# A change to a kernel

A Trainium2 kernel in raw Bass. Each change is traced through the code before it is run; then its result is given, and at the end why.

## The inputs

From the reference program:

~~~python
kernel_name = 'mk_seq_preln_d4_jaxref_r8_07a5ff'
~~~

The reference program's inputs, by name, type and shape:

~~~text
L0_attn_x: float32 [16, 256, 128]
L0_attn_Wqkv: float32 [384, 128]
L0_attn_Wproj: float32 [128, 128]
L0_attn_bproj: float32 [128]
L0_ffn_w_gate: int32 [384, 128]
L0_ffn_w_up: int32 [384, 128]
L0_ffn_w_down: int32 [128, 384]
L1_attn_Wqkv: float32 [128, 384]
L1_attn_bqkv: float32 [384]
L1_attn_Wout: float32 [128, 128]
L1_attn_bout: float32 [128]
L1_ffn_router_w: float32 [16, 128]
L1_ffn_correction_bias: float32 [16]
L1_ffn_gate_w: float32 [16, 128, 32]
L1_ffn_up_w: float32 [16, 128, 32]
L1_ffn_down_w: float32 [16, 32, 128]
L1_ffn_shared_gate_w: float32 [256, 128]
L1_ffn_shared_up_w: float32 [256, 128]
L1_ffn_shared_down_w: float32 [128, 256]
L2_attn_in_proj_w: float32 [128, 128]
L2_attn_conv_w: float32 [128, 1, 4]
L2_attn_conv_b: float32 [128]
L2_attn_W_q: float32 [128, 128]
L2_attn_W_k: float32 [128, 128]
L2_attn_W_v: float32 [128, 128]
L2_attn_W_alpha: float32 [128, 128]
L2_attn_b_alpha: float32 [128]
L2_attn_W_beta: float32 [128, 128]
L2_attn_b_beta: float32 [128]
L2_attn_out_proj_w: float32 [128, 128]
L2_ffn_W1: float32 [512, 128]
L2_ffn_b1: float32 [512]
L2_ffn_W2: float32 [128, 512]
L2_ffn_b2: float32 [128]
L3_attn_Wr: float32 [128, 2]
L3_attn_br: float32 [2]
L3_attn_step_bias: float32 [3]
L3_attn_ln1_g: float32 [128]
L3_attn_ln1_b: float32 [128]
L3_attn_ln2_g: float32 [128]
L3_attn_ln2_b: float32 [128]
L3_attn_ls1: float32 [128]
L3_attn_ls2: float32 [128]
L3_attn_Wqkv: float32 [128, 384]
L3_attn_Wout: float32 [128, 128]
L3_attn_Wgate: float32 [128, 128]
L3_attn_Win_ssm: float32 [128, 256]
L3_attn_conv_w: float32 [128, 1, 4]
L3_attn_conv_b: float32 [128]
L3_attn_Wout_ssm: float32 [128, 128]
L3_attn_Wg: float32 [128, 8]
L3_attn_W1: float32 [8, 128, 256]
L3_attn_W2: float32 [8, 256, 128]
L3_attn_W3: float32 [8, 128, 256]
L3_ffn_router_kernel_DE: float32 [128, 8]
L3_ffn_kernel_gating_EDF: float32 [8, 128, 256]
L3_ffn_kernel_up_EDF: float32 [8, 128, 256]
L3_ffn_kernel_down_EFD: float32 [8, 256, 128]
~~~

## The kernel

This version passes the check below. Parts that the changes do not touch are left out, as marked.

~~~python
from contextlib import ExitStack
import numpy as np
import concourse.bass as bass
from concourse import mybir
F32 = mybir.dt.float32
F32R = mybir.dt.float32r
BF16 = mybir.dt.bfloat16
I32 = mybir.dt.int32
ALU = mybir.AluOpType
ACT = mybir.ActivationFunctionType
AX = mybir.AxisListType
P = 128
BATCH, T, C = 16, 256, 128
TILES = BATCH * T // P
BLK = 512
NBLK = BATCH * T // BLK
H, HD = 16, 8
LN_EPS = 1e-5
BIG = 1e30
ROWS, SORTED = BATCH * T, 2 * TILES + 7
# ... lines 21 to 40 left out
        self.sem, self.per, self.base = sem, per, base
    def at(self, it, k=None):
        return self.base + it * self.per + (self.per if k is None else k)
# ... lines 44 to 60 left out
        self.ps = ctx.enter_context(nc.psum_tensor("ps", [P, 8, 512], F32))
        self.X = self.sb("X", [P, TILES, C])
# ... lines 63 to 65 left out
        self.scr = self.sb("scr", [P, 4992])
# ... lines 67 to 71 left out
        at = 4096
# ... lines 73 to 86 left out
        self.xn = self.sb("xn", [P, 4, C])
        self.logits = self.sb("logits", [P, TILES, 16])
        self.combine = self.sb("combine", [P, TILES, 16])
        self.small = self.sb("small", [P, 512])
        self.arrive = {n: self.sem("arrive_" + n) for n in
                       ("x", "const", "mask", "l0", "wint", "l1a", "l1f", "l2a", "l2f", "l3a", "l3m", "l3f")}
# ... lines 93 to 100 left out
        found = {}
# ... lines 102 to 109 left out
        at, views = 0, {}
# ... lines 111 to 116 left out
        out, at = [], 0
        base = self.scr if base is None else base
# ... lines 119 to 134 left out
    def add_phase(self, **engines):
        self.phases.append(engines)
# ... lines 137 to 146 left out
    def __init__(self, k, tiles, bank, router=None, tail_t=None, scale=None, shift=None, src=None, natural=None):
        self.k, self.J, self.bank, self.router, self.tail_t = k, tiles, bank, router, tail_t
        self.scale, self.shift, self.src, self.natural = scale, shift, src, natural
# ... lines 150 to 176 left out
    def dve(self, dve, it):
        self.stats(dve, it)
        self.normalise(dve, it)
# ... lines 180 to 190 left out
        pool.tensor_copy(k.XT[:, bass.ts(it, self.J * P)], self.tail_t).then_inc(self.e["kept"].sem, 1)
    def pool(self, pool, it):
        self.pool_rstd(pool, it)
        if self.router is not None:
            self.pool_keep(pool, it)
    def pe(self, pe, it):
        k = self.k
        pe.wait_ge(self.e["xn_ready"].sem, self.e["xn_ready"].at(it))
        if begun(it):
            pe.wait_ge(self.e["xt_ready"].sem, self.e["xt_ready"].at(it - 1))
        for j in range(self.J):
            ins = pe.transpose(k.ps[:, self.bank, j * P:(j + 1) * P], self.out(it, j), k.w["const"]["ident"])
        ins.then_inc(self.e["turned"].sem, 1)
# ... lines 204 to 207 left out
            pe.wait_ge(self.e["logits_read"].sem, self.e["logits_read"].at(it - 1))
# ... lines 209 to 216 left out
        src = k.ps[:, self.bank, 0:self.J * P]
        if self.router is not None:
            if begun(it) and self.natural is None:
                act.wait_ge(self.e["kept"].sem, self.e["kept"].at(it - 1))
# ... lines 221 to 235 left out
        ins.then_inc(self.e["logits_read"].sem, 1)
def phase_setup(k):
    nc = k.nc
    ln = Norm(k, 4, 0)
# ... lines 240 to 247 left out
    def pool(pool):
        for name in PRIMED:
            pool.sem_inc(k.events[name][0], 1)
        pool.memset(k.neghalf[:, :], -0.5)
        pool.drain()
        over(pool, NBLK, lambda it: ln.pool(pool, it))
        pool.wait_ge(k.arrive["wint"], 16)
        pool.tensor_copy(k.wl0f, k.wint)
        pool.drain()
        pool.tensor_scalar(k.wl0f, k.wl0f, 1.0 / 127.0, None, ALU.mult)
        pool.drain()
    def dve(dve):
        dve.wait_ge(k.arrive["x"], 16)
        over(dve, NBLK, lambda it: ln.dve(dve, it))
        dve.wait_ge(k.arrive["const"], 16)
    def act(act):
        over(act, NBLK, lambda it: ln.act(act, it))
    def pe(pe):
        pe.wait_ge(k.arrive["const"], 16)
        over(pe, NBLK, lambda it: ln.pe(pe, it))
    k.add_phase(sp=sp, pool=pool, dve=dve, act=act, pe=pe)
def phase_linear_attention(k):
    nc, ps, w, cst = k.nc, k.ps, k.w["l0"], k.w["const"]
    e = k.signals(NBLK, bias_added=1, q_ready=1, kv_ready=1, q_read=1, k_read=1, v_ready=1, phq_ready=1, phk_ready=1,
                  prod_ready=1, bd_ready=1, out_ready=1, norm_ready=1, o_turned=1, oT_kept=1, proj_ready=1, proj_read=1)
    ln = Norm(k, 4, 6)
    eq, rq, ek, rk, phq, phk, vb, bd, den, o, oT = k.carve(
        (512,), (512,), (512,), (512,), (2, 512), (4, 128), (4, 129), (2, 144), (4, 16), (4, 128), (512,), base=k.scr2)
    ones_set = k.sem("ones_set")
    heads16 = cst["bd8"].rearrange("p (h d) -> p h d", d=8)[:, :, 0]
    def tl(it):
        return slice(4 * it, 4 * it + 4)
# ... lines 280 to 286 left out
    def pool(pool):
        pool.memset(vb[:, :, 128:129], 1.0).then_inc(ones_set, 1)
        pool.wait_ge(k.arrive["l0"], 16)
        for it in range(NBLK):
            pool.tensor_tensor(k.X[:, tl(it), :], k.X[:, tl(it), :], row4(w["bproj"]), ALU.add).then_inc(
                e["bias_added"].sem, 1)
        for it in range(NBLK):
            ln.pool(pool, it)
# ... lines 295 to 374 left out
    def dve(dve):
# ... lines 376 to 384 left out
        def blocks(b):
            wait(dve, "prod_ready", b)
            wait(dve, "out_ready", b - 1)
            both = ps[:, 3, :].rearrange("p (s c) -> p s c", s=2)
# ... lines 389 to 409 left out
            dve.drain().then_inc(e["proj_read"].sem, 1)
# ... lines 411 to 422 left out
    k.add_phase(pool=pool, pe=pe, act=act, dve=dve)
def phase_ffn(k, w, chunks, per_y, func=ACT.Silu, b1=None, comb_t=None, routed=0, comb=None, finish=None, ln=None,
              pre=None, store=None, consts=None, begin=None):
    nc, ps = k.nc, k.ps
# ... lines 427 to 432 left out
    gate, up, down = w
# ... lines 434 to 580 left out
    def pool(pool):
        if ln:
            over(pool, NBLK, lambda it: ln.pool(pool, it))
        if consts:
            consts.pool(pool)
    k.add_phase(pe=pe, act=act, dve=dve, pool=pool,
                **({"sp": store(e)} if store else {"sp": consts.sp} if consts else {}))
def tiles4(ap):
    return ap.rearrange("p (j c) -> p j c", c=P)
def row4(ap, n=4):
    return ap.rearrange("p (a c) -> p a c", a=1).broadcast_to([P, n, ap.shape[1]])
def pick_first_max(dve, v, code, work, picked):
    top, eq = work
# ... lines 594 to 608 left out
def spread_last(ap, m):
    return ap.rearrange("p (n a) -> p n a", a=1).broadcast_to([P, ap.shape[1], m])
def phase_route_groups(k, comb_t):
    nc, ps, cst, w = k.nc, k.ps, k.w["const"], k.w["l1f"]
    e = k.signals(1, bounded=1, score_exp=1, combined=1)
    t = k.signals(NBLK, staged=1, comb_turned=1, comb_kept=1)
    expn, score, sb, eq, picked, sel, top, gs, g1, g2, geq, stage = k.carve(
        (32, 16), (32, 16), (32, 16), (32, 16), (32, 16), (32, 16), (256,), (32, 4), (32, 4), (32, 4), (32, 4), (4, 16))
    def act(act):
        act.wait_ge(e["bounded"].sem, e["bounded"].at(0))
        act.activation(expn, expn, ACT.Exp, scale=-1.0).then_inc(e["score_exp"].sem, 1)
        def body(it):
            act.wait_ge(t["comb_turned"].sem, t["comb_turned"].at(it))
            act.activation(comb_t[0:16, bass.ts(it, BLK)], ps[0:16, 0, :], ACT.Copy).then_inc(t["comb_kept"].sem, 1)
        over(act, NBLK, body)
    def pe(pe):
        pe.wait_ge(e["combined"].sem, e["combined"].at(0))
        def body(it):
            pe.wait_ge(t["staged"].sem, t["staged"].at(it))
            if begun(it):
                pe.wait_ge(t["comb_kept"].sem, t["comb_kept"].at(it - 1))
            for j in range(4):
                ins = pe.transpose(ps[0:16, 0, j * P:(j + 1) * P], stage[:, j, :], cst["ident"])
            ins.then_inc(t["comb_turned"].sem, 1)
        over(pe, NBLK, body)
    def pool(pool):
        pool.wait_ge(e["combined"].sem, e["combined"].at(0))
        def body(it):
            if begun(it):
                pool.wait_ge(t["comb_turned"].sem, t["comb_turned"].at(it - 1))
            k.step(pool)
            pool.tensor_copy(stage, k.combine[:, bass.ts(it, 4), :]).then_inc(t["staged"].sem, 1)
        over(pool, NBLK, body)
# ... lines 642 to 683 left out
    k.add_phase(pe=pe, act=act, dve=dve, pool=pool)
# ... lines 685 to 695 left out
        (2, 4, 256), (2, 4, 256), (2, 4, 256), (2, 256), (2, 2, 4, 32), (2, 2, 128), base=k.scr_r))
class AttentionConstants:
    def __init__(self, k, name, w, biased, causal):
        self.k, self.name, self.w, self.biased, self.causal = k, name, w, biased, causal
# ... lines 700 to 714 left out
    def pool(self, pool):
        k, w, e = self.k, self.w, self.e
        Vp, ob, wqk, wo, rd, nf, bqk, bvc, qa, ka, split, mt, comb, sel = attention_buffers(k)
        vh = Vp.rearrange("p b a (h c) -> p b a h c", h=2)
        pool.wait_ge(k.arrive[self.name], 16)
# ... lines 720 to 724 left out
        for n, src in enumerate(("wq", "wk")):
# ... lines 726 to 740 left out
    def dve(self, dve):
        k, w = self.k, self.w
        bvc, sel = attention_buffers(k)[7], attention_buffers(k)[13]
        code, prod = k.carve((8,), (128,), base=k.scr2[:, 9400:9728])
        rows_of = lambda at: k.w["const"]["ident"][:, at:at + 100:33]
        dve.wait_ge(k.arrive["const"], 16)
# ... lines 747 to 749 left out
        dve.tensor_reduce(code[:, 4:5], k.w["const"]["ident"][:, 16:128:32], AX.X, ALU.add)
# ... lines 751 to 757 left out
        if self.biased:
            dve.wait_ge(k.arrive[self.name], 16)
            dve.tensor_tensor(prod, k.w["const"]["ident"], w["bv"], ALU.mult)
            dve.drain()
            dve.tensor_reduce(bvc, prod, AX.X, ALU.add)
        dve.drain()
def written_out(eng, n, body, late, stages):
    for it in range(n):
# ... lines 766 to 772 stand in the diff
                  heads_ready=1, heads_turned=1, heads_kept=1, proj_ready=1, proj_read=1)
    spread = k.signals(BATCH // 2, load_0=128, load_1=128, load_2=128, load_3=128)
    PT, on, oT, tmp = k.carve((2, 4, 512), (2, 128), (256,), (2, 128), base=k.scr)
# ... lines 776 to 784 stand in the diff
        return (b + 1, s - 1) if s else (b, 7)
# ... lines 786 to 799 left out
    def pool(pool):
        def combined(c, half):
# ... lines 802 to 808 left out
            n = nf[:, half, 0:3:2] if causal else nf[:, half, 0:2]
            four = n.rearrange("p q (a c) -> p q a c", a=1).broadcast_to([P, 2, 4, 8])
            pool.tensor_copy(comb[:, half, :, :, 0:8], four)
# ... lines 812 to 826 stand in the diff
        def turned_scores(b, s, turn):
            g, x, half, par = s // 2, s % 2, s // 4, b % 2
            pair = (2 * x, 2 * x + 1)
            if turn == 0:
                if s % 4 == 0:
                    pe.wait_ge(e["mt_kept"].sem, e["mt_kept"].at(b, half + 1))
# ... lines 833 to 884 left out
                    pe.wait_ge(e["v_kept"].sem, e["v_kept"].at(c))
# ... lines 886 to 897 left out
                pe.wait_ge(e["mt_kept"].sem, e["mt_kept"].at(c + 1, 2))
            if has(c - 1):
                pe.wait_ge(ln.e["logits_read"].sem, ln.e["logits_read"].at(c - 1))
# ... lines 901 to 910 left out
                pe.wait_ge(e["mt_kept"].sem, e["mt_kept"].at(c - 2, 1))
# ... lines 912 to 914 left out
                pe.wait_ge(e["v_kept"].sem, e["v_kept"].at(c - 2))
# ... lines 916 to 921 left out
        def turn_maxima(c, half):
# ... lines 923 to 928 left out
                pe.wait_ge(e["v_kept"].sem, e["v_kept"].at(c))
            else:
                if has(c - 2):
                    pe.wait_ge(e["proj_read"].sem, e["proj_read"].at(c - 2))
                if has(c - 1):
                    pe.wait_ge(e["mt_kept"].sem, e["mt_kept"].at(c - 1, 2))
                if has(c - 3):
                    pe.wait_ge(ln.e["logits_read"].sem, ln.e["logits_read"].at(c - 3))
# ... lines 937 to 952 left out
        def route(c):
            pe.wait_ge(ln.e["xt_ready"].sem, ln.e["xt_ready"].at(c))
            if has(c - 1):
                pe.wait_ge(ln.e["logits_read"].sem, ln.e["logits_read"].at(c - 1))
# ... lines 957 to 961 left out
        for b, s in steps:
# ... lines 963 to 982 left out
                project_values(b + 1)
# ... lines 984 to 994 stand in the diff
            act.wait_ge(e["st_ready"].sem, e["st_ready"].at(b, s + 1))
# ... lines 996 to 999 left out
            act.activation(PT[:, g % 2, 2 * x:2 * x + 2, :], ps[:, 4:6, :],
                           ACT.Exp).then_inc(e["prob_ready"].sem, 1)
# ... lines 1002 to 1009 left out
        def keep_maxima(c, half):
# ... lines 1011 to 1017 left out
            act.activation(mt[:, half, :], ps[:, 7, 0:256], ACT.Copy).then_inc(e["mt_kept"].sem, 1)
        def keep_values(c):
# ... lines 1020 to 1025 left out
            ins.then_inc(e["v_kept"].sem, 1)
# ... lines 1027 to 1040 left out
        def keep_logits(c):
            act.wait_ge(ln.e["logits_ready"].sem, ln.e["logits_ready"].at(c))
            n = ln.router.shape[1]
            act.activation(k.logits[:, 2 * c:2 * c + 2, 0:n], ps[:, 7, 256:256 + 2 * n].rearrange("p (j n) -> p j n", n=n),
                           ACT.Copy).then_inc(ln.e["logits_read"].sem, 1)
        for b, s in steps:
# ... lines 1047 to 1055 left out
                keep_maxima(b, 1)
            if s == 2 and has(b - 2):
# ... lines 1058 to 1068 stand in the diff
            dve.wait_ge(e["nat_ready"].sem, e["nat_ready"].at(c, p + 1))
            if p % 4 == 0 and has(c - 1):
                dve.wait_ge(e["comb_ready"].sem, e["comb_ready"].at(c - 1, half + 1))
            blocks = 4 if causal else 2
# ... lines 1073 to 1079 left out
        def low(c):
# ... lines 1081 to 1084 left out
            for n in range(2):
                dve.scalar_tensor_tensor(split[:, c % 2, 2 * n + 1, :], ps[:, 7, n * 256:n * 256 + 256], bqk[:, n:n + 1],
                                         split[:, c % 2, 2 * n, :].bitcast(F32), ALU.add,
                                         ALU.subtract).then_inc(e["qk_split"].sem, 1)
        def normalised(c):
# ... lines 1090 to 1095 left out
            for m in range(2):
                ins = dve.tensor_tensor(on.rearrange("p t (a m d) -> p m t a d", m=2, d=HD)[:, m],
                                        turned[:, 2 * m:2 * m + 2, :, 0, :],
# ... lines 1099 to 1107 stand in the diff
                normalised(b - 1)
            if s == 5 and has(b - 1):
                dve.wait_ge(e["proj_ready"].sem, e["proj_ready"].at(b - 1))
                finish(dve, b - 1, ps[:, 7, 0:256].rearrange("p (t c) -> p t c", c=P), tmp, e)
# ... lines 1112 to 1117 stand in the diff
    for n in range(1, 4):
        dve.drain()
# ... lines 1120 to 1123 left out
def phase_delta_inputs(k, qkv, alpha, beta, la, gam):
    nc, ps, cst, w = k.nc, k.ps, k.w["const"], k.w["l2a"]
# ... lines 1126 to 1133 left out
    def tl(it):
        return slice(4 * it, 4 * it + 4)
    def there(it):
        return 0 <= it < NBLK
    def wait(eng, name, it, n=None):
# ... lines 1139 to 1142 left out
    def pe(pe):
        pe.wait_ge(k.arrive["l2a"], 16)
# ... lines 1145 to 1218 left out
    def pool(pool):
        for it in range(NBLK):
            wait(pool, "norms_ready", it)
            wait(pool, "scaled", it - 1)
            pool.tensor_tensor(rn, n2, k.neghalf[:, 0:16], ALU.pow).then_inc(e["inverse_norms"].sem, 1)
    def dve(dve):
# ... lines 1225 to 1247 left out
        def scale(it):
# ... lines 1249 to 1267 left out
    k.add_phase(pe=pe, act=act, pool=pool, dve=dve)
def phase_delta_rule(k, qkv, beta, la, gam):
    nc, ps, cst, w = k.nc, k.ps, k.w["const"], k.w["l2a"]
# ... lines 1271 to 1276 left out
    ln = Norm(k, 4, 7)
    slu, ratio, fade, kqo = k.carve((8, 128), (8, 128), (8, 128), (2, 2, 384))
    tri, Y0, XY, T1, XTm, levels, first, eye, U, S, R, oT, wkt, dim = k.carve(
        (2, 8, 256), (8, 64), (2, 2, 4, 64), (8, 64), (8, 128), (5, 64), (64,), (64,), (4, 128), (2, 128), (2, 128),
        (512,), (2, 128), (2, 128), base=k.scr2)
# ... lines 1282 to 1292 left out
    def tl(it):
        return slice(4 * it, 4 * it + 4)
# ... lines 1295 to 1304 left out
    def wait(eng, name, it, n=None):
# ... lines 1306 to 1339 left out
    def pe(pe):
# ... lines 1341 to 1369 left out
        def small(out, left, right, start, pos, stop=False):
            return pe.matmul(out, left, right, start=start, stop=stop, tile_position=pos, skip_group_check=True)
        def low(it, un, a):
# ... lines 1373 to 1567 left out
            act.activation(chunk(U, c), tiles4(ps[:, 6 + c, 0:256]), ACT.Copy).then_inc(e[name + "kept"].sem, 1)
# ... lines 1569 to 1706 left out
    k.add_phase(pe=pe, act=act, dve=dve, pool=pool)
def phase_ternary(k, names):
    ps, cst, w = k.ps, k.w["const"], k.w["l2f"]
# ... lines 1710 to 1712 left out
    def pe(pe):
        for n in range(len(names)):
            pe.wait_ge(e["abs_rows"].sem, e["abs_rows"].at(n))
            pe.matmul(ps[:, 0, 2 * n:2 * n + 1], ones, part[:, n:n + 1], start=True, stop=True).then_inc(e["abs_sum"].sem, 1)
# ... lines 1717 to 1738 left out
    k.add_phase(pe=pe, dve=dve)
def phase_mix_inputs(k, xp, ssm, gate, wsum, rest):
    nc, ps, w, cst = k.nc, k.ps, k.w["l3a"], k.w["const"]
# ... lines 1742 to 1745 left out
    def pool(pool):
        def body(it):
            if begun(it):
                pool.wait_ge(e["nat_in"].sem, e["nat_in"].at(it - 1))
            k.step(pool)
            pool.tensor_copy(xs, k.XT[:, bass.ts(it, BLK)]).then_inc(e["xs_ready"].sem, 1)
        over(pool, NBLK, body)
# ... lines 1753 to 1772 left out
    def act(act):
        def body(it):
            act.wait_ge(e["xz_ready"].sem, e["xz_ready"].at(it))
            act.activation(zg, ps[:, 1, :], ACT.Sigmoid).then_inc(e["z_gate"].sem, 1)
            act.wait_ge(e["nat_in"].sem, e["nat_in"].at(it))
            if begun(it):
                act.wait_ge(e["gg_used"].sem, e["gg_used"].at(it - 1))
            act.activation(gg, tiles4(ps[:, 2, :]), ACT.Sigmoid).then_inc(e["g_gate"].sem, 1)
            act.wait_ge(e["conv_ready"].sem, e["conv_ready"].at(it))
            act.activation(sg, c, ACT.Sigmoid).then_inc(e["conv_gate"].sem, 1)
            act.wait_ge(e["r_biased"].sem, e["r_biased"].at(it))
            act.activation(r, r, ACT.Sigmoid).then_inc(e["r_kept"].sem, 1)
        over(act, NBLK, body)
# ... lines 1786 to 1828 left out
    k.add_phase(pe=pe, act=act, pool=pool, dve=dve)
class Dispatch:
    def __init__(self, k, rows, weights, soft, factor=None):
        self.k, self.rows, self.weights, self.soft, self.factor = k, rows, weights, soft, factor
        self.e = k.signals(NBLK, shifted=1, prob_exp=1, chosen=1, ranked=1, places=1, second_named=1,
                           **(dict(gap_ready=1, gap_exp=1) if soft else {}))
        self.sent = [k.signals(NBLK // 2, **{"scatter_%d" % n: 64})["scatter_%d" % n] for n in range(4)]
        self.kept = k.XT[:, 0:TILES * (P + 1)].rearrange("p (t c) -> p t c", c=P + 1)
        self.names = self.kept.bitcast(I32)[:, :, P:P + 1].rearrange("p t a -> p (t a)")
# ... lines 1838 to 1943 stand in the diff
        pe.matmul(out, k.w["const"]["upinc"], self.both.rearrange("p t n -> p (t n)"), start=True, stop=False,
                  skip_group_check=True)
        for t in range(4):
# ... lines 1947 to 1967 stand in the diff
        dve.tensor_copy(self.names[:, self.tl(b)], self.name[:, 1, self.tl(b)]).then_inc(self.e["second_named"].sem, 1)
    def send(self, pool, b, n):
        e = self.e
        name = "places" if n == 0 else "second_named"
        pool.wait_ge(e[name].sem, e[name].at(b))
        for t in range(4 * b, 4 * b + 4):
            pool.indirect_dma_start(self.rows, bass.IndirectOffsetOnAxis(ap=self.place[:, n, t:t + 1], axis=0),
                                    self.kept[:, t, :], None).then_inc(self.sent[2 * n + b % 2].sem, 16)
# ... lines 1976 to 2036 stand in the diff
    IN, OUT = 8, 4
# ... lines 2038 to 2048 left out
            eng.wait_ge(stores[j % 4].sem, stores[j % 4].at(j // 4))
    def arrived(eng, j):
# ... lines 2051 to 2056 stand in the diff
            landed(sp, j - IN)
            arrived(sp, j - 4)
            sp.dma_start(xin[:, j % IN, :], d.rows[bass.ds(row, P), :]).then_inc(loads[j % 4].sem, 16)
    def pe(pe):
        pe.wait_ge(arrive, 16)
# ... lines 2062 to 2065 left out
        def gate_up(j):
            wait(pe, "xt_ready", j)
            wait(pe, "kept", j)
# ... lines 2069 to 2089 left out
    def act(act):
        act.wait_ge(arrive, 16)
        def keep_weights(j):
            at = act.value_load(d.table[0:1, 0, j:j + 1], min_val=0, max_val=7 * 256)
            wait(act, "gu_ready", j - 2)
            act.activation(here[:, j % 2], gate_up_of[:, :, bass.ds(at, 256)], ACT.Copy).then_inc(e["kept"].sem, 1)
# ... lines 2096 to 2129 left out
    def pool(pool):
        for j in range(SORTED):
            wait(pool, "out_read", j)
            landed(pool, j - 4)
            pool.indirect_dma_start(results, bass.IndirectOffsetOnAxis(ap=names[:, j % IN, P:P + 1], axis=0),
                                    y[:, j % OUT, :], None).then_inc(stores[j % 4].sem, 16)
        for j in range(SORTED - OUT, SORTED):
            landed(pool, j)
    k.add_phase(sp=sp, pe=pe, act=act, dve=dve, pool=pool)
class Gathered:
    def __init__(self, k, results, weights, into):
        self.k, self.weights, self.into = k, weights, into
# ... lines 2142 to 2151 left out
    def dve(self, dve, b):
        dve.wait_ge(self.back[b % 2].sem, self.back[b % 2].at(b // 2))
        for n in range(2):
            for j in range(4):
                t = 4 * b + j
                ins = dve.scalar_tensor_tensor(self.into[:, t, :], self.y[:, b % 2, 4 * n + j, :],
                                               self.weights[:, n, t:t + 1], self.into[:, t, :], ALU.mult, ALU.add)
            if n == 0:
                dve.drain()
# ... lines 2161 to 2167 stand in the diff
    def dve(dve):
        d.prepare(dve)
        for b in range(NBLK + 2):
            if b < NBLK:
                g.dve(dve, b)
                ln.stats(dve, b)
# ... lines 2174 to 2189 stand in the diff
                ln.pe(pe, b)
                ln.pe_route(pe, b)
    def act(act):
        for b in range(NBLK + 1):
            if b:
# ... lines 2195 to 2200 stand in the diff
            if b < NBLK:
                ln.pool_rstd(pool, b)
            if 0 <= b - 1 < NBLK:
                d.send(pool, b - 1, 0)
            if 0 <= b - 2 < NBLK:
                d.send(pool, b - 2, 1)
        d.all_sent(pool)
    k.add_phase(sp=sp, dve=dve, pe=pe, act=act, pool=pool)
def phase_last_rows(k, g, out):
    def sp(sp):
        for b in range(NBLK + 2):
            if b < NBLK:
                g.sp(sp, b)
            if b >= 2:
                sp.wait_ge(g.e["rows_done"].sem, g.e["rows_done"].at(b - 2))
                tl = slice(4 * (b - 2), 4 * (b - 2) + 4)
                sp.dma_start(out[:, tl, :], k.X[:, tl, :]).then_inc(k.stored, 16)
        sp.wait_ge(k.stored, 16 * NBLK)
    def dve(dve):
        for b in range(NBLK):
            g.dve(dve, b)
    k.add_phase(sp=sp, dve=dve)
def eight_layers(nc, dram):
    with ExitStack() as ctx:
        k = Kernel(nc, ctx, dram)
        region = lambda at, n: k.region[:, at:at + n * TILES].rearrange("p (t c) -> p t c", t=TILES)
        X = k.X
        phase_setup(k)
        phase_linear_attention(k)
        def add_y(bias=None):
            def finish(dve, it, acc, tmp, e):
# ... lines 2232 to 2244 left out
        def add_attention(dve, it, y, tmp, e):
            dve.tensor_tensor(tmp, y, row4(k.w["l1a"]["bout"], 2), ALU.add).then_inc(e["proj_read"].sem, 1)
# ... lines 2247 to 2258 left out
        results = nc.dram_tensor("results", (2 * ROWS + 15 * P, P), F32, kind="Internal").ap()
        spare = k.logits.rearrange("p t c -> p (t c)")
        spare_made, spares = k.sem("spare_made"), k.sem("spares")
        def make_spare(dve):
            tmp = spare[:, 2 * P:2 * P + 32]
            dve.tensor_reduce(tmp[:, 0:1], k.w["const"]["low"], AX.X, ALU.add)
            dve.memset(spare[:, 0:P], 0.0)
            dve.tensor_scalar(tmp[:, 16:31], k.w["const"]["code16"][:, 0:15], -float(P), 16.0 * P + 2 * ROWS - 1, ALU.mult,
                              ALU.add)
# ... lines 2268 to 2272 left out
        def fill_tables(sp):
            sp.wait_ge(spare_made, 1)
            for rows in (rows_m, rows_f):
                tiles = rows.rearrange("(m p) c -> p m c", p=P)
                for n in range(15):
                    at, much = (TILES * n, TILES) if n < 8 else (TILES * 8 + n - 8, 1)
                    sp.dma_start(tiles[:, at:at + much, :], row4(spare[:, n:n + P + 1], much)).then_inc(spares, 16)
# ... lines 2280 to 2289 left out
        xp, ssm, gate = region(0, 128), region(4096, 128), region(8192, 128)
        def load_experts(sp):
            sp.wait_ge(spares, 16 * 30)
            sp.dma_start(k.wload["l3m"], dram["l3m"]).then_inc(k.arrive["l3m"], 16)
# ... lines 2294 to 2298 left out
        def blend(dve, it, y, tmp, e):
            tl = bass.ts(it, 2)
            dve.tensor_tensor(tmp, y, gate[:, tl, :], ALU.mult).then_inc(e["proj_read"].sem, 1)
# ... lines 2302 to 2308 left out
        wsum, ls2 = k.small[:, 320:352], w["ls2"]
# ... lines 2310 to 2312 left out
        both_of = lambda n: k.wload[n][:, first[n]:first[n] + 4096].rearrange("p (n c) -> p n c", n=2)
# ... lines 2314 to 2327 stand in the diff
        phase_sorted_experts(k, d, (both_of("l3f"), f["down"]), results, k.arrive["l3f"])
        phase_last_rows(k, Gathered(k, results, d.weights, X), dram["out"])
# ... lines 2330 to 2348 left out
    ln = Norm(k, 4, 7, scale=w["g1"], shift=w["be1"], src=lambda t: xp[:, t, :])
# ... lines 2350 to 2370 left out
    def pool(pool):
        def body(it):
            pool.wait_ge(first["var1_ready"].sem, first["var1_ready"].at(it))
            if begun(it):
                pool.wait_ge(ln.e["xn_ready"].sem, ln.e["xn_ready"].at(it - 1))
            pool.tensor_tensor(k.rstd[:, :], k.vare[:, :], k.neghalf[:, 0:4], ALU.pow).then_inc(first["rstd1_ready"].sem, 1)
            ln.pool(pool, it)
        over(pool, NBLK, body)
        consts.pool(pool)
    def act(act):
        act.wait_ge(k.arrive["l3a"], 16)
        over(act, NBLK, lambda it: ln.act(act, it))
    def pe(pe):
        over(pe, NBLK, lambda it: ln.pe(pe, it))
    k.add_phase(dve=dve, pool=pool, act=act, pe=pe, sp=consts.sp)
# ... lines 2386 to 2416 left out
def layout(x):
# ... lines 2418 to 2427 left out
    w["l1f"] = dict(router=g("L1_ffn_router_w").T, bias=rows(g("L1_ffn_correction_bias")),
                    gate=np.concatenate([flat(g("L1_ffn_gate_w")), g("L1_ffn_shared_gate_w").T], 1),
                    up=np.concatenate([flat(g("L1_ffn_up_w")), g("L1_ffn_shared_up_w").T], 1),
                    down=np.concatenate([chunked(g("L1_ffn_down_w").reshape(512, P)),
# ... lines 2432 to 2449 left out
    w["l3f"] = dict(router=g("L3_ffn_router_kernel_DE"), gate=flat(g("L3_ffn_kernel_gating_EDF")),
                    up=flat(g("L3_ffn_kernel_up_EDF")), down=chunked(g("L3_ffn_kernel_down_EFD").reshape(2048, P)))
# ... lines 2452 to 2471 left out
~~~

## The check

Each version is built for the chip and then run in the instruction-level simulator with its race detector on. The run must end, and the outputs must be finite and agree with the reference within bounds. A version can fail by a data race, a semaphore race, a deadlock, NaN or inf, wrong values, a read of memory that it has not written, or a refusal by the build. The simulator fills memory that was never written with NaN and refuses most reads of bytes that still belong to an earlier tile.

## Change 1, to the kernel above

~~~diff
--- before.py
+++ after.py
@@ -766,7 +766,7 @@
         body(it, (lambda stage: late(it - 1, stage)) if it else (lambda stage: None))
     for stage in range(stages):
         late(n - 1, stage)
-def phase_attention(k, name, w, biased, causal, finish, ln):
+def phase_attention(k, name, w, biased, causal, finish, ln, sort=None, spares=None):
     nc, ps, cst = k.nc, k.ps, k.w["const"]
     e = k.signals(BATCH, qk_ready=1, qk_high=2, qk_split=2, nat_ready=8, max_ready=8, max_joined=2, comb_ready=2, mt_turned=2,
                   mt_kept=2, st_ready=8, prob_ready=8, pv_done=4, v_ready=1, v_kept=1, o_kept=1, o_turned=1,
@@ -776,9 +776,12 @@
     Vp, ob, wqk, wo, rd, nf, bqk, bvc, qa, ka, split, mt, comb, sel = attention_buffers(k)
     vh = Vp.rearrange("p b a (h c) -> p b a h c", h=2)
     i100, mnat = k.mpack[:, 0:128], k.mpack[:, 128:640]
+    count = ps[:, 7, 0:40]
     steps = [(b, s) for b in range(-2, BATCH + 1) for s in range(8)]
     def has(c):
         return 0 <= c < BATCH
+    def routed(b):
+        return (b - 3) // 2 if sort and b >= 3 and b % 2 else None
     def here(c, half):
         return spread["load_%d" % (2 * (c % 2) + half)]
     def nat_of(b, s):
@@ -812,15 +815,24 @@
             pool.drain()
             pool.tensor_tensor(comb[:, half, :, :, 8:16], four, comb[:, half, :, :, 0:8].bitcast(F32),
                                ALU.subtract).then_inc(e["comb_ready"].sem, 1)
+        if sort:
+            pool.wait_ge(spares, 16 * 30)
         for b in range(-1, BATCH + 1):
             if has(b):
                 combined(b, 1)
+            if sort and b >= 4:
+                sort.send(pool, b // 2 - 2, b % 2)
             if has(b + 1):
                 combined(b + 1, 0)
             if has(b - 1):
                 ln.pool_rstd(pool, b - 1)
                 if ln.natural is None:
                     ln.pool_keep(pool, b - 1)
+        if sort:
+            sort.send(pool, NBLK - 1, 0)
+            sort.send(pool, NBLK - 2, 1)
+            sort.send(pool, NBLK - 1, 1)
+            sort.all_sent(pool)
     def pe(pe):
         pe.wait_ge(k.arrive["mask"], 16)
         pe.wait_ge(k.arrive["l1f"], 16)
@@ -984,11 +996,22 @@
             if s == 0 and has(b - 2):
                 if has(b):
                     pe.wait_ge(e["v_kept"].sem, e["v_kept"].at(b))
+                if sort and b >= 4 and b % 2 == 0:
+                    pe.wait_ge(sort.e["places"].sem, sort.e["places"].at(routed(b - 1)))
                 ln.pe(pe, b - 2)
+            if s == 7 and routed(b) is not None:
+                if has(b + 1):
+                    pe.wait_ge(e["mt_kept"].sem, e["mt_kept"].at(b + 1, 1))
+                pe.wait_ge(e["proj_read"].sem, e["proj_read"].at(b - 1))
+                sort.rank(pe, routed(b), count)
             if has(b if s > 1 else b - 1):
                 values(*((b, s // 2 - 1, s % 2) if s > 1 else (b - 1, 3, s)))
+        if sort:
+            pe.wait_ge(sort.e["places"].sem, sort.e["places"].at(NBLK - 2))
         ln.pe(pe, BATCH - 1)
         route(BATCH - 1)
+        if sort:
+            sort.rank(pe, NBLK - 1, count)
     def act(act):
         def exponentials(b, s):
             g, x = s // 2, s % 2
@@ -1058,11 +1081,15 @@
                 keep_logits(b - 2)
             if s == 4 and has(b - 1):
                 keep_heads(b - 1)
+            if s == 5 and routed(b) is not None:
+                sort.exps(act, routed(b))
             if s == 6 and has(b + 1):
                 keep_maxima(b + 1, 0)
                 keep_values(b + 1)
         ln.act(act, BATCH - 1)
         keep_logits(BATCH - 1)
+        if sort:
+            sort.exps(act, NBLK - 1)
     def dve(dve):
         def maxima(c, p):
             half, at = p // 4, 4 * ((p // 2) % 2) + 2 * (p % 2)
@@ -1099,9 +1126,19 @@
                                         rd[:, 2 * m:2 * m + 2, :].rearrange("p t (a u) -> p t a u", u=1).broadcast_to(
                                             [P, 2, 8, HD]), ALU.mult)
             ins.then_inc(e["heads_ready"].sem, 1)
+        if sort:
+            sort.prepare(dve)
         for b, s in steps:
             if has(nat_of(b, s)[0]):
                 maxima(*nat_of(b, s))
+            if s == 4 and routed(b) is not None:
+                dve.wait_ge(ln.e["logits_read"].sem, ln.e["logits_read"].at(b - 2))
+                sort.choose(dve, routed(b))
+            if s == 6 and sort and b >= 4 and b % 2 == 0:
+                sort.name_second(dve, b // 2 - 2)
+            if s == 7 and routed(b) is not None:
+                sort.places(dve, routed(b), count)
+                sort.weigh(dve, routed(b))
             if s == 1 and has(b + 2):
                 low(b + 2)
             if s == 3 and has(b - 1):
@@ -1112,6 +1149,13 @@
                 ln.stats(dve, b - 1)
             if s == 6 and has(b - 1):
                 ln.normalise(dve, b - 1)
+        if sort:
+            dve.wait_ge(ln.e["logits_read"].sem, ln.e["logits_read"].at(BATCH - 1))
+            sort.choose(dve, NBLK - 1)
+            sort.places(dve, NBLK - 1, count)
+            sort.weigh(dve, NBLK - 1)
+            sort.tables(dve, k.scr)
+            sort.name_second(dve, NBLK - 1)
     k.add_phase(pool=pool, pe=pe, act=act, dve=dve, sp=sp)
 def conv_taps(dve, c, x, cw, cb):
     dve.tensor_scalar(c, x, cw[:, 3:4], cb, ALU.mult, ALU.add)
@@ -1838,106 +1882,86 @@
         self.ones = k.combine.rearrange("p t c -> p (t c)")[:, 0:P]
         self.place = k.small.bitcast(I32)[:, 64:128].rearrange("p (n t) -> p n t", t=TILES)
         self.table = k.small.bitcast(I32)[:, 128:272].rearrange("p (n j) -> p n j", j=72)
-        self.name = k.small.bitcast(I32)[:, 384:448].rearrange("p (n t) -> p n t", t=TILES)
-        self.base = k.small[:, 448:456]
-    def carve(self, base):
-        (self.tile_no, self.number, self.first_row, self.v, self.p, self.eq, self.sel, self.both, self.prod, self.found,
-         self.top, self.pair, self.n_rows, self.over, self.tiles, self.low, self.upto, self.j, self.done, self.of,
-         self.before, self.whole) = self.k.carve(
-             (32,), (2, 32), (8,), (4, 8), (4, 8), (4, 8), (2, 4, 8), (5, 8), (2, 4, 8), (2, 4), (8,), (2, 4), (8,), (8, 32),
-             (8,), (8, 8), (8,), (72,), (72, 8), (72,), (72,), (2, 72), base=base)
+        (name, self.number, self.tile_no, self.first_row, self.base, self.top8, self.down, at8, self.at, self.sel, self.both,
+         self.prod, self.found, self.t, self.r) = k.carve(
+             (2, 32), (2, 32), (32,), (8,), (8,), (4, 8), (4, 8), (4, 8), (4, 2), (4, 2, 8), (5, 8), (4, 2, 8), (4, 2), (4,),
+             (4,), base=k.xn.rearrange("p t c -> p (t c)"))
+        self.name, self.at8 = name.bitcast(I32), at8.bitcast(mybir.dt.uint32)
     def tl(self, b):
         return slice(4 * b, 4 * b + 4)
     def prepare(self, dve):
         code, low = self.k.w["const"]["code16"], self.k.w["const"]["low"]
         dve.tensor_scalar(self.tile_no[:, 0:16], code, -1.0, 16.0, ALU.mult, ALU.add)
         dve.tensor_scalar(self.tile_no[:, 16:32], code, -1.0, 32.0, ALU.mult, ALU.add)
-        dve.tensor_reduce(self.top[:, 0:1], low, AX.X, ALU.add)
+        dve.tensor_reduce(self.t[:, 0:1], low, AX.X, ALU.add)
         dve.memset(self.ones, 1.0)
         dve.memset(self.both, 0.0)
         dve.drain()
-        dve.tensor_scalar(self.top[:, 1:2], self.top[:, 0:1], float(TILES), -float(TILES), ALU.mult, ALU.add)
+        dve.tensor_scalar(self.t[:, 1:2], self.t[:, 0:1], float(TILES), -float(TILES), ALU.mult, ALU.add)
         dve.tensor_scalar(self.first_row, self.tile_no[:, 0:8], float(ROWS), -1.0, ALU.mult, ALU.add)
-        for n in range(3):
-            dve.tensor_scalar(self.j[:, 32 * n:min(32 * n + 32, 72)], self.tile_no[:, 0:min(32, 72 - 32 * n)], 32.0 * n, None,
-                              ALU.add)
-        dve.tensor_tensor(self.low, spread_last(self.tile_no[:, 0:8], 8), row4(self.tile_no[:, 0:8], 8), ALU.is_ge)
-        dve.drain()
-        dve.tensor_scalar(self.number[:, 0, :], self.tile_no, self.top[:, 1:2], None, ALU.add)
+        dve.drain()
+        dve.tensor_scalar(self.number[:, 0, :], self.tile_no, self.t[:, 1:2], None, ALU.add)
         dve.tensor_copy(self.base, self.first_row)
         dve.drain()
         dve.tensor_scalar(self.number[:, 1, :], self.number[:, 0, :], float(TILES * P), None, ALU.add)
         dve.drain()
         dve.tensor_copy(self.name, self.number)
-        dve.drain()
-        dve.tensor_copy(self.names, self.name[:, 0, :])
         dve.drain()
     def choose(self, dve, b):
         k, e = self.k, self.e
-        code8 = k.w["const"]["code16"][:, 8:16]
-        v, p, eq, sel, top = self.v, self.p, self.eq, self.sel, self.top
-        dve.tensor_reduce(top[:, 0:4], k.logits[:, self.tl(b), 0:8], AX.X, ALU.max)
-        dve.drain()
-        dve.tensor_tensor(v, k.logits[:, self.tl(b), 0:8], spread_last(top[:, 0:4], 8),
-                          ALU.subtract).then_inc(e["shifted"].sem, 1)
-        dve.wait_ge(e["prob_exp"].sem, e["prob_exp"].at(b))
-        dve.tensor_reduce(top[:, 0:4], v, AX.X, ALU.add)
-        dve.drain()
-        dve.reciprocal(top[:, 4:8], top[:, 0:4])
-        dve.drain()
-        dve.tensor_tensor(p, v, spread_last(top[:, 4:8], 8), ALU.mult)
-        dve.drain()
-        for n in range(2):
-            dve.tensor_reduce(self.pair[:, n, :], p, AX.X, ALU.max)
-            dve.drain()
-            dve.tensor_tensor(eq, p, spread_last(self.pair[:, n, :], 8), ALU.is_equal)
-            dve.drain()
-            dve.tensor_tensor(eq, eq, row4(code8, 4), ALU.mult)
-            dve.drain()
-            dve.tensor_reduce(top[:, 0:4], eq, AX.X, ALU.max)
-            dve.drain()
-            dve.tensor_tensor(sel[:, n], eq, spread_last(top[:, 0:4], 8), ALU.is_equal)
-            dve.drain()
-            if n == 0:
-                dve.scalar_tensor_tensor(p, sel[:, 0], -BIG, p, ALU.mult, ALU.add)
-                dve.drain()
         if b:
             dve.wait_ge(e["ranked"].sem, e["ranked"].at(b - 1))
-        dve.tensor_tensor(self.both[:, 0:4, :], sel[:, 0], sel[:, 1], ALU.add).then_inc(e["chosen"].sem, 1)
-        w = self.weights
-        if self.soft:
-            dve.tensor_tensor(top[:, 0:4], self.pair[:, 1, :], self.pair[:, 0, :],
-                              ALU.subtract).then_inc(e["gap_ready"].sem, 1)
-            dve.wait_ge(e["gap_exp"].sem, e["gap_exp"].at(b))
-            dve.tensor_scalar_add(top[:, 4:8], top[:, 0:4], 1.0)
-            dve.drain()
-            dve.reciprocal(w[:, 0, self.tl(b)], top[:, 4:8])
-            dve.drain()
-            dve.tensor_tensor(w[:, 1, self.tl(b)], top[:, 0:4], w[:, 0, self.tl(b)], ALU.mult)
-        else:
-            dve.tensor_tensor(top[:, 0:4], self.pair[:, 0, :], self.pair[:, 1, :], ALU.add)
-            dve.drain()
-            dve.tensor_scalar_add(top[:, 0:4], top[:, 0:4], 1e-8)
-            dve.drain()
-            dve.reciprocal(top[:, 4:8], top[:, 0:4])
-            dve.drain()
-            for n in range(2):
-                dve.tensor_tensor(w[:, n, self.tl(b)], self.pair[:, n, :], top[:, 4:8], ALU.mult)
-        dve.drain()
-        if self.factor is not None:
-            for n in range(2):
-                dve.tensor_tensor(w[:, n, self.tl(b)], w[:, n, self.tl(b)], self.factor[:, self.tl(b)], ALU.mult)
-            dve.drain()
+        for j in range(4):
+            dve.max(self.top8[:, j, :], k.logits[:, 4 * b + j, 0:8])
+        dve.drain()
+        for j in range(4):
+            dve.max_index(self.at8[:, j, :], self.top8[:, j, :], k.logits[:, 4 * b + j, 0:8])
+        dve.tensor_tensor(self.down, self.top8, self.top8[:, :, 0:1].broadcast_to([P, 4, 8]),
+                          ALU.subtract).then_inc(e["shifted"].sem, 1)
+        dve.drain()
+        dve.tensor_copy(self.at, self.at8[:, :, 0:2])
+        dve.drain()
+        dve.tensor_tensor(self.sel.rearrange("p t n c -> p (t n) c"), row4(self.tile_no[:, 0:8], 8),
+                          spread_last(self.at.rearrange("p t n -> p (t n)"), 8), ALU.is_equal)
+        dve.drain()
+        dve.tensor_tensor(self.both[:, 0:4, :], self.sel[:, :, 0], self.sel[:, :, 1], ALU.add).then_inc(e["chosen"].sem, 1)
     def exps(self, act, b):
         e = self.e
         act.wait_ge(e["shifted"].sem, e["shifted"].at(b))
-        act.activation(self.v, self.v, ACT.Exp).then_inc(e["prob_exp"].sem, 1)
+        act.activation(self.down, self.down, ACT.Exp).then_inc(e["prob_exp"].sem, 1)
+    def gap_exps(self, act, b):
+        e = self.e
+        act.wait_ge(e["gap_ready"].sem, e["gap_ready"].at(b))
+        act.activation(self.t, self.t, ACT.Exp).then_inc(e["gap_exp"].sem, 1)
+    def weigh(self, dve, b):
+        e, w, t, r = self.e, self.weights, self.t, self.r
+        second = self.down[:, :, 1]
+        dve.wait_ge(e["prob_exp"].sem, e["prob_exp"].at(b))
+        dve.tensor_reduce(r, self.down, AX.X, ALU.add)
+        dve.drain()
         if self.soft:
-            act.wait_ge(e["gap_ready"].sem, e["gap_ready"].at(b))
-            act.activation(self.top[:, 0:4], self.top[:, 0:4], ACT.Exp).then_inc(e["gap_exp"].sem, 1)
-    def rank(self, pe, b):
+            dve.reciprocal(r, r)
+            dve.drain()
+            dve.tensor_scalar(t, second, 1.0, None, ALU.subtract)
+            dve.drain()
+            dve.tensor_tensor(t, t, r, ALU.mult).then_inc(e["gap_ready"].sem, 1)
+            dve.wait_ge(e["gap_exp"].sem, e["gap_exp"].at(b))
+            dve.tensor_scalar(r, t, 1.0, None, ALU.add)
+            second = t
+        else:
+            dve.tensor_scalar(t, r, 1e-8, 1.0, ALU.mult, ALU.add)
+            dve.drain()
+            dve.tensor_tensor(r, t, second, ALU.add)
+        dve.drain()
+        dve.reciprocal(w[:, 0, self.tl(b)], r)
+        dve.drain()
+        if self.factor is not None:
+            dve.tensor_tensor(w[:, 0, self.tl(b)], w[:, 0, self.tl(b)], self.factor[:, self.tl(b)], ALU.mult)
+            dve.drain()
+        dve.tensor_tensor(w[:, 1, self.tl(b)], second, w[:, 0, self.tl(b)], ALU.mult)
+        dve.drain()
+    def rank(self, pe, b, out):
         k, e = self.k, self.e
-        out = k.ps[:, 0, 0:40]
         pe.wait_ge(e["chosen"].sem, e["chosen"].at(b))
         if b:
             pe.wait_ge(e["places"].sem, e["places"].at(b - 1))
@@ -1947,21 +1971,22 @@
             ins = pe.matmul(out[:, 8 * t + 8:40].rearrange("p (t n) -> p t n", n=8), self.ones,
                             row4(self.both[:, t, :], 4 - t), start=False, stop=(t == 3), skip_group_check=True)
         ins.then_inc(e["ranked"].sem, 1)
-    def places(self, dve, b):
-        k, e = self.k, self.e
+    def places(self, dve, b, out):
+        e = self.e
+        dve.tensor_copy(self.names[:, self.tl(b)], self.name[:, 0, self.tl(b)])
         dve.wait_ge(e["ranked"].sem, e["ranked"].at(b))
-        up = k.ps[:, 0, 0:40].rearrange("p (t n) -> p t n", n=8)
-        dve.tensor_tensor(self.v, up[:, 0:4], row4(self.base, 4), ALU.add)
+        up = out.rearrange("p (t n) -> p t n", n=8)
+        dve.tensor_tensor(self.top8, up[:, 0:4], row4(self.base, 4), ALU.add)
         dve.drain()
         dve.tensor_tensor(self.base, self.base, up[:, 4], ALU.add)
-        for n in range(2):
-            dve.tensor_tensor(self.prod[:, n], self.v, self.sel[:, n], ALU.mult)
-        dve.drain()
-        dve.tensor_reduce(self.found.rearrange("p n t -> p (n t)"), self.prod.rearrange("p n t c -> p (n t) c"), AX.X,
+        dve.tensor_tensor(self.prod, self.top8.rearrange("p t (a c) -> p t a c", a=1).broadcast_to([P, 4, 2, 8]), self.sel,
+                          ALU.mult)
+        dve.drain()
+        dve.tensor_reduce(self.found.rearrange("p t n -> p (t n)"), self.prod.rearrange("p t n c -> p (t n) c"), AX.X,
                           ALU.add)
         dve.drain()
-        dve.tensor_copy(self.place[:, :, self.tl(b)], self.found).then_inc(e["places"].sem, 1)
-        dve.drain()
+        dve.tensor_copy(self.place[:, :, self.tl(b)].rearrange("p n t -> p t n"), self.found)
+        dve.drain().then_inc(e["places"].sem, 1)
     def name_second(self, dve, b):
         s = self.sent[b % 2]
         dve.wait_ge(s.sem, s.at(b // 2))
@@ -1976,61 +2001,42 @@
     def all_sent(self, pool):
         for s in self.sent:
             pool.wait_ge(s.sem, s.at(NBLK // 2 - 1))
-    def tables(self, dve):
-        dve.tensor_tensor(self.n_rows, self.base, self.first_row, ALU.subtract)
+    def tables(self, dve, room):
+        n_rows, over, tiles, low, upto, tile, done, of, before, whole = self.k.carve(
+            (8,), (8, 32), (8,), (8, 8), (8,), (72,), (72, 8), (72,), (72,), (2, 72), base=room)
+        dve.tensor_tensor(n_rows, self.base, self.first_row, ALU.subtract)
+        dve.tensor_tensor(low, spread_last(self.tile_no[:, 0:8], 8), row4(self.tile_no[:, 0:8], 8), ALU.is_ge)
+        for n in range(3):
+            dve.tensor_scalar(tile[:, 32 * n:min(32 * n + 32, 72)], self.tile_no[:, 0:min(32, 72 - 32 * n)], 32.0 * n, None,
+                              ALU.add)
+        dve.drain()
         dve.tensor_scalar(self.tile_no, self.tile_no, float(P), None, ALU.mult)
         dve.drain()
-        dve.tensor_tensor(self.over, spread_last(self.n_rows, 32), row4(self.tile_no, 8), ALU.is_gt)
-        dve.drain()
-        dve.tensor_reduce(self.tiles, self.over, AX.X, ALU.add)
-        dve.drain()
-        dve.tensor_tensor(self.low, self.low, row4(self.tiles, 8), ALU.mult)
-        dve.drain()
-        dve.tensor_reduce(self.upto, self.low, AX.X, ALU.add)
-        dve.drain()
-        dve.tensor_tensor(self.done, row4(self.upto, 72), spread_last(self.j, 8), ALU.is_le)
-        dve.drain()
-        dve.tensor_reduce(self.of, self.done, AX.X, ALU.add)
-        dve.drain()
-        dve.tensor_tensor(self.done, self.done, row4(self.tiles, 72), ALU.mult)
-        dve.drain()
-        dve.tensor_reduce(self.before, self.done, AX.X, ALU.add)
-        dve.drain()
-        dve.tensor_tensor(self.before, self.j, self.before, ALU.subtract)
-        dve.tensor_scalar(self.whole[:, 0, :], self.of, 7.0, 256.0, ALU.min, ALU.mult)
-        dve.tensor_scalar(self.of, self.of, float(ROWS), None, ALU.mult)
-        dve.drain()
-        dve.scalar_tensor_tensor(self.whole[:, 1, :], self.before, float(P), self.of, ALU.mult, ALU.add)
-        dve.drain()
-        dve.tensor_copy(self.table, self.whole)
-        dve.drain()
-def phase_dispatch(k, d, spares, load):
-    d.carve(k.scr[:, 2900:])
-    def dve(dve):
-        d.prepare(dve)
-        for b in range(NBLK + 1):
-            if b < NBLK:
-                d.choose(dve, b)
-                d.places(dve, b)
-            if b:
-                d.name_second(dve, b - 1)
-        d.tables(dve)
-    def act(act):
-        for b in range(NBLK):
-            d.exps(act, b)
-    def pe(pe):
-        for b in range(NBLK):
-            d.rank(pe, b)
-    def pool(pool):
-        pool.wait_ge(spares, 16 * 30)
-        for b in range(NBLK + 1):
-            if b < NBLK:
-                d.send(pool, b, 0)
-            if b:
-                d.send(pool, b - 1, 1)
-        d.all_sent(pool)
-    k.add_phase(dve=dve, act=act, pe=pe, pool=pool, sp=load)
-def phase_sorted_experts(k, d, w, results, arrive, affine=None, scale=None, beside=None):
+        dve.tensor_tensor(over, spread_last(n_rows, 32), row4(self.tile_no, 8), ALU.is_gt)
+        dve.drain()
+        dve.tensor_reduce(tiles, over, AX.X, ALU.add)
+        dve.drain()
+        dve.tensor_tensor(low, low, row4(tiles, 8), ALU.mult)
+        dve.drain()
+        dve.tensor_reduce(upto, low, AX.X, ALU.add)
+        dve.drain()
+        dve.tensor_tensor(done, row4(upto, 72), spread_last(tile, 8), ALU.is_le)
+        dve.drain()
+        dve.tensor_reduce(of, done, AX.X, ALU.add)
+        dve.drain()
+        dve.tensor_tensor(done, done, row4(tiles, 72), ALU.mult)
+        dve.drain()
+        dve.tensor_reduce(before, done, AX.X, ALU.add)
+        dve.drain()
+        dve.tensor_tensor(before, tile, before, ALU.subtract)
+        dve.tensor_scalar(whole[:, 0, :], of, 7.0, 256.0, ALU.min, ALU.mult)
+        dve.tensor_scalar(of, of, float(ROWS), None, ALU.mult)
+        dve.drain()
+        dve.scalar_tensor_tensor(whole[:, 1, :], before, float(P), of, ALU.mult, ALU.add)
+        dve.drain()
+        dve.tensor_copy(self.table, whole)
+        dve.drain()
+def phase_sorted_experts(k, d, w, results, arrive, affine=None, scale=None, beside=None, load=None):
     ps, cst = k.ps, k.w["const"]
     gate_up_of, down = w
     e = k.signals(SORTED, turned=1, xt_ready=1, kept=1, gu_ready=1, act_ready=1, h_ready=1, out_ready=1, out_read=1)
@@ -2051,6 +2057,8 @@
         if there(j):
             eng.wait_ge(loads[j % 4].sem, loads[j % 4].at(j // 4))
     def sp(sp):
+        if load:
+            load(sp)
         for j in range(SORTED):
             row = sp.value_load(d.table[0:1, 1, j:j + 1], min_val=0, max_val=8 * ROWS + 6 * P)
             wait(sp, "turned", j - IN)
@@ -2161,7 +2169,7 @@
         ins.then_inc(self.e["rows_done"].sem, 1)
         dve.drain()
 def phase_between(k, g, d, ln):
-    d.carve(k.scr[:, 2900:])
+    count = k.ps[:, 0, 0:40]
     def sp(sp):
         for b in range(NBLK):
             g.sp(sp, b)
@@ -2174,16 +2182,18 @@
             if 0 <= b - 1 < NBLK:
                 dve.wait_ge(ln.e["logits_read"].sem, ln.e["logits_read"].at(b - 1))
                 d.choose(dve, b - 1)
-                d.places(dve, b - 1)
             if b < NBLK:
                 ln.normalise(dve, b)
+            if 0 <= b - 1 < NBLK:
+                d.weigh(dve, b - 1)
+                d.places(dve, b - 1, count)
             if 0 <= b - 2 < NBLK:
                 d.name_second(dve, b - 2)
-        d.tables(dve)
+        d.tables(dve, k.scr[:, 2900:])
     def pe(pe):
         for b in range(NBLK + 1):
             if b:
-                d.rank(pe, b - 1)
+                d.rank(pe, b - 1, count)
             if b < NBLK:
                 if b:
                     pe.wait_ge(ln.e["logits_read"].sem, ln.e["logits_read"].at(b - 1))
@@ -2195,6 +2205,9 @@
                 d.exps(act, b - 1)
             if b < NBLK:
                 ln.act(act, b)
+            if b:
+                d.gap_exps(act, b - 1)
+            if b < NBLK:
                 ln.act_route(act, b)
     def pool(pool):
         for b in range(NBLK + 2):
@@ -2314,14 +2327,13 @@
         d = Dispatch(k, rows_m, two_weights(k.small[:, 0:64]), False, factor=wsum)
         phase_attention(k, "l3a", w, False, False, blend,
                         Norm(k, 2, 7, router=w["wg"], tail_t=tail_t, scale=w["g2"], shift=w["be2"],
-                             src=lambda t: xp[:, t, :], natural=d.kept))
+                             src=lambda t: xp[:, t, :], natural=d.kept), sort=d, spares=spares)
         def late_load(sp):
             sp.dma_start(k.wload["l3f"], dram["l3f"]).then_inc(k.arrive["l3f"], 16)
-        phase_dispatch(k, d, spares, late_load)
         def halted(dve, t):
             dve.scalar_tensor_tensor(X[:, t, :], xp[:, t, :], wsum[:, t:t + 1], X[:, t, :], ALU.mult, ALU.add)
         phase_sorted_experts(k, d, (both_of("l3m"), m["down"]), results, k.arrive["l3m"], affine=(w["g2"], w["be2"]),
-                             scale=ls2, beside=halted)
+                             scale=ls2, beside=halted, load=late_load)
         g = Gathered(k, results, d.weights, X)
         d = Dispatch(k, rows_f, two_weights(k.combine.rearrange("p t c -> p (t c)")[:, P:P + 64]), True)
         phase_between(k, g, d, Norm(k, 4, 7, router=f["router"], tail_t=k.scr2[:, 8192:8704], natural=d.kept))
~~~

### Trace

1. The hunks in order.
   - `phase_attention` signature: `sort`, `spares`.
   - `count = ps[:, 7, 0:40]` (bank 7) and `routed(b)`: odd b from 3 give blocks 0 to 6.
   - Pool: waits for `spares`, then scatters by `sort.send` and `all_sent`.
   - PE: a `places` wait before `ln.pe`, `sort.rank` at s = 7, and a tail.
   - ACT: `sort.exps` at s = 5 and in the tail.
   - DVE: `prepare`, `choose`, `name_second`, `places`, `weigh`, `tables`.
   - `Dispatch`: scratch moves into `k.xn`; selection by `max` and `max_index`; `gap_exps` and `weigh` split off; `places` increments on a drain.
   - `tables` carves its own room. `phase_dispatch` goes, and its load passes to `phase_sorted_experts`.
   - `phase_between`: bank 0 `count`, new order, `gap_exps`.
   - Call sites follow.

2. Does the carve fit `xn`? Sizes: 64+64+32+8+8+32+32+32+8+64+40+64+8+4+4 = 464 floats, against 4 × 128 = 512. It fits. Both norms run with a Dispatch carry `natural=d.kept`, and `natural` is what replaces the normal output. The body of `Norm.out` is left out, so no other `xn` user is visible.

3. Is the selection right? `tile_no[:, 0:8]` is 16 minus `code16`, and the old code took `code16[:, 8:16]` as the codes of eight experts, so `tile_no` counts up from 0. `max` over eight logits gives them sorted; a drain precedes `max_index`. `at8` is uint32 and `at` is a float copy, compared with 0 to 7. `sel` has shape (4, 2, 8), and both operands of its compare are [P, 8, 8]. `down` is logit minus top.

4. Are the weights right? With S the sum of the exponentials and e2 the second, the hard case gives t = 1e-8·S + 1, r = t + e2 and w0 = 1/r. This equals p1/(p1+p2+1e-8). w1 = e2·w0. In the soft case t = (e2 − 1)/S = p2 − p1, then its exponential; w0 = 1/(1+t), w1 = t·w0. Both agree with the removed lines. `weigh` waits for `prob_exp` before it reads `down`.

5. Are the scatter counts and order right? Pool at b = 4 sends (0,0), at b = 5 (0,1), at b = 16 (6,0). The tail sends (7,0), (6,1), (7,1): every pair once. `send(0, 0)` waits for `places` 0 from DVE at (3,7). `send(0, 1)` waits for `second_named` 0 from DVE at (4,6), which itself waits for the first scatter. Before that scatter Pool needs only `combined(4, 1)`, whose maxima end at DVE step (4,0). No cycle there.

6. Can the per-step waits close a cycle? For b = 3: ACT copies logits 1 at s = 2, DVE chooses block 0 at s = 4 after `logits_read.at(1)`, ACT takes exponentials at s = 5, PE ranks at s = 7, DVE takes places at s = 7. PE also waits for `mt_kept.at(4, 1)` (ACT at s = 6) and `proj_read.at(2)` (DVE at s = 5). These run forward in step order. For b = 15, `has(16)` is false and only `proj_read.at(14)` is waited for. In the tail, block 7 is chosen after logits 15. No deadlock is seen in the printed lines.

7. Is `tables` in `k.scr` safe? It takes 8+256+8+64+8+72+576+72+72+144 = 1280 of 4992 floats, over `PT`. DVE arrives after `logits_read.at(15)`, and PE issues `route(15)` after its whole step loop. The Trainium skill's TensorE page says matmuls complete in program order, so the `PT` reads are over.

8. Who uses bank 7 around the rank? ACT copies maxima by `act.activation(mt[:, half, :], ps[:, 7, 0:256], ...)`. DVE `low` reads all 512 columns. `Norm(k, 2, 7, ...)` transposes into it, and logits sit at column 256. The bank of the projected values is in left-out lines, but the guards show it. `ln.pe(b - 2)`, a bank 7 writer, first waits `pe.wait_ge(e["v_kept"].sem, e["v_kept"].at(b))`. `turn_maxima` has a branch that waits for `v_kept.at(c)`, and a projection waits for `v_kept.at(c - 2)`. The other branch of `turn_maxima` waits for `logits_read`, whose columns differ from the maxima's, so this code guards the bank as a whole. Values therefore share bank 7 with the maxima.

9. Is the rank ordered after the reading of those values? PE calls `project_values(b + 1)` on the line just above `if s == 0 and has(b - 2):`, so in any step s ≤ 7 of b it is issued before that step's rank. ACT does, at s = 6, `keep_maxima(b + 1, 0)` and then `keep_values(b + 1)`.

   For b = 3, the rank waits for:
   - `mt_kept.at(4, 1)`, which fires when the maxima copy ends, before `keep_values(4)` has run;
   - `proj_read.at(2)`, from DVE at s = 5;
   - `chosen` 0, from DVE at s = 4;
   - no earlier `places`, as block 0 has none.

   None comes after `v_kept.at(4)`. PE may thus start the rank matmul with `start=True` into `ps[:, 7, 0:40]` while ACT copies the values of batch 4 out of bank 7, or before it has begun.

10. Does anything else hold the rank back? The next `v_kept.at(4)` wait on this path is at step (4,0), after the rank. DVE's `places` read waits only for `ranked`, so it too may meet ACT's read. Whether the value columns overlap 0:40 is in left-out lines. If they do, the rank overwrites values not yet copied. If not, it is still a PE write beside an ACT read in one bank and quadrant, which the Trainium skill's PSUM page lists as a collision whatever the columns. The same holds for b = 5, 7, …, 13; b = 15 has no next batch.

11. Is the rank protected on the other side? At (4,0) PE waits for `places` of `routed(3)` = 0 before `ln.pe(2)`. The last `ln.pe(15)` waits for `places` 6. `places` now increments on the drain, after both reads of `up`. This side closes, unless a left-out line writes bank 7 earlier in step (4,0).

12. Does `phase_between` hold? PE order is rank(b−1), then norm b; ACT takes exponentials, `ln.act`, `gap_exps`, `ln.act_route`; DVE takes choose, normalise, weigh, places. `weigh` needs `gap_exps(b-1)`, which ACT issues after `ln.act(b)`, which needs norm b, which DVE normalises before `weigh`. No cycle. `count` is in bank 0, away from the norm's bank 7.

13. Forecast: the arithmetic, the counts and the forward order hold. The one open place is the rank at s = 7, which waits for the maxima copy of batch b + 1 but not for its value copy in the same bank. It is met first at b = 3, and a race detector sees unordered PE and ACT accesses to bank 7. The remaining doubt is the value projection's left-out lines.

Verdict before the run: it fails with a data race (chance of passing: 27 in 100).

### Result

The version failed with a data race.

~~~text
PsumBankConflict: PSUM bank conflict (core 0): PE WRITE(ps) and the earlier Activation READ(ps) both use PSUM bank 7, partitions 0-31, and nothing orders them: the earlier instruction is Activation instruction #844 and engine PE is only synchronized with Activation instructions through #842.
Prior Instruction I-21821 : ACT Activation out=[dt.float32@scr2_set+6192:[[9728, 128], [96, 8], [32, 2], [1, 8]]] in=[dt.float32@ps_set+3848:[[4096, 128], [16, 16], [1, 8]], 0, 1, 0] func=ActivationFunctionType.Copy  update:S[v_kept]++1
Current Instruction I-12295 :  PE Matmult wait:S[chosen]>=1 out=[dt.float32@ps_set+3584:[[4096, 128], [1, 40]]] in=[dt.float32@xn_set+344:[[512, 128], [1, 40]], dt.float32@w_const_set+256:[[2198, 128], [1, 128]]] start_tensor_calc=True stop_tensor_calc=False tile_size=(128, 128) tile_position=(0, 0) 
~~~

## Trying a fix

Step 9 found this fault. The message's `chosen` >= 1 is block 0's rank, and #844 carries `v_kept`. PE's offset 3584 is bank 7, columns 0:40; ACT's 3848 starts at column 264, so only the bank is shared. The repair must order the rank after `v_kept` of b + 1.

~~~diff
--- before.py
+++ after.py
@@ -1002,5 +1002,5 @@
             if s == 7 and routed(b) is not None:
                 if has(b + 1):
-                    pe.wait_ge(e["mt_kept"].sem, e["mt_kept"].at(b + 1, 1))
+                    pe.wait_ge(e["v_kept"].sem, e["v_kept"].at(b + 1))
                 pe.wait_ge(e["proj_read"].sem, e["proj_read"].at(b - 1))
                 sort.rank(pe, routed(b), count)
~~~

ACT issues `keep_values(b + 1)` after `keep_maxima(b + 1, 0)`, so the new wait covers both copies, and `ln.pe` already relies on the same one. PE issues `project_values(b + 1)` before the rank, so no cycle is visible. The block at b = 15 skips the wait, having no next batch. The remaining risk is a left-out bank 7 writer between the rank and the `places` wait, or a fault hidden behind this first one. Chance of passing: 85 in 100.

The patched version passed the check.

The pass confirms that waiting for `v_kept` at b + 1 orders the rank behind the value copy; the patched version was not run on a chip. The patch cures the fault and keeps the whole change. The replaced `mt_kept` wait is not lost: ACT issues `keep_maxima(b + 1, 0)` before `keep_values(b + 1)`. The condition on `project_values(b + 1)` stands in left-out lines; the pass bears out that the new wait closes no cycle. The printed lines show no second place to mend.

## Why change 1 failed

The rule that decides goes by bank and quadrant, not address; the message and the Trainium skill's PSUM page both state it. Before the change this rank used bank 0 in `phase_dispatch`, apart from the attention phase, and the printed PE write `ln.pe(b - 2)` into bank 7 waited for `v_kept`.

On a chip. A chip would be harmed if the two overlap: the PSUM page measures an error and wrong data for a TensorE write against a ScalarE read in one bank and quadrant, disjoint columns included. Not run there.

The trace in hindsight. The forecast was right. Step 9 decided it, on step 8's inference that the values lie in bank 7. That inference rested on left-out lines and was drawn from the `v_kept` guards; the message confirms it.

Step 5 is false in "needs only `combined(4, 1)`": earlier on the Pool queue also stand `pool.wait_ge(spares, 16 * 30)` and `ln.pool_rstd(pool, 2)`. Step 6's "only `proj_read.at(14)` is waited for" at b = 15 leaves out the waits inside `rank`, for `chosen` 6 and `places` 5.

Step 10's doubt about overlap is settled for the named read: no column is shared. Its second hazard, DVE's `places` read beside ACT's value read, is absent from the patched version, because `ranked` now follows `v_kept`. The 464 and 1280 floats recount correctly. Step 3's count up from 0 rested on unprinted `code16` contents.

To carry over. When a PE write is moved into a PSUM bank that a running phase already uses, list every ACT and DVE read or write of that bank, in the quadrants written, that could run beside it, and match each to an ordering, before or after the write. A wait on the first of two consecutive ACT copies does not cover the second, even at other columns.
